# A change to a kernel

A Trainium2 kernel in raw Bass. Each change is traced through the code before it is run; then its result is given, and at the end why.

## The inputs

From the reference program:

~~~python
kernel_name = 'mk_vit_tower_d1_tok_img1024_r4_171a2c'
~~~

The reference program's inputs, by name, type and shape:

~~~text
x: float32 [64, 3, 112, 112]
L0_tok_W: float32 [768, 256]
L0_tok_b: float32 [256]
L0_attn_w_qkv: float32 [256, 768]
L0_attn_w_proj: float32 [256, 256]
L0_attn_b_proj: float32 [256]
L0_ffn_Wr: float32 [8, 256]
L0_ffn_Wqkv: float32 [8, 256, 384]
L0_ffn_Wo: float32 [8, 128, 256]
~~~

## The kernel

This version passes the check below. Parts that the changes do not touch are left out, as marked.

~~~python
from contextlib import ExitStack
import concourse.bass as bass
from concourse import mybir
F32 = mybir.dt.float32
F32R = mybir.dt.float32r
ALU = mybir.AluOpType
ACT = mybir.ActivationFunctionType
AX = mybir.AxisListType.X
P = 128
T = 49
TP = 64
IMGS = 2
PAIRS = 32
D = 256
DC = D // P
KC = 768 // P
PATCH_COLS = IMGS * T
HEADS, HD = 16, 16
HC = HEADS // 2
SC = HC * T
EPS = 1e-5
E, HP, SLOTS = 8, 128, 6
ROT = 32
PS = IMGS * SLOTS
# ... lines 25 to 31 left out
C_ID = 0
C_COS = C_ID + P
C_SIN = C_COS + HD
C_CAUSAL = C_SIN + HD
C_HEAD = C_CAUSAL + T
C_ROT = C_HEAD + HC
C_MASKF = C_ROT + P
C_SLOT = C_MASKF + GS
C_END = C_SLOT + SLOTS
def view(tile, p0, n, off, dims, dtype=None):
    base = tile[p0:p0 + n, bass.ds(off, 1)] if not isinstance(off, int) else tile[p0:p0 + n, off:off + 1]
    if dtype is not None:
        base = base.bitcast(dtype)
    return bass.AP(tensor=base.tensor, offset=base.offset, ap=[list(base.ap[0])] + [list(d) for d in dims])
def wait(eng, sem, value):
    if isinstance(value, int) and value <= 0:
        return
    eng.wait_ge(sem, value)
def pair_loads(u, j):
    return (u // 2 + 1) * 16 if isinstance(u, int) else (u - j) * 8 + 16
def three_passes(w, x):
    return ((w[0], x[0]), (w[1], x[0]), (w[0], x[1]))
def exists(u, n):
    return not isinstance(u, int) or 0 <= u < n
UNROLL = 4
def run_steps(eng, step, first, loop_from, loop_to, last):
    for t in range(first, loop_from):
        step(t, t % 2)
    with eng.Fori(0, (loop_to - loop_from) // UNROLL) as i:
        for j in range(UNROLL):
            step(i * UNROLL + (loop_from + j), j % 2)
    for t in range(loop_to, last):
        step(t, t % 2)
def build_attention(nc, io, h_all, logits, consts):
    with ExitStack() as ctx:
        def sb(name, cols, dtype=F32):
            return ctx.enter_context(nc.sbuf_tensor(name, [P, cols], dtype))
        def parts(name, cols):
            return sb(name + "_hi", cols, F32R), sb(name + "_lo", cols, F32R)
        def sem(name):
            return ctx.enter_context(nc.semaphore(name))
        w_tok = sb("w_tok", KC * D)
        w_tok_parts = parts("w_tok", KC * D)
        w_qkv_parts = parts("w_qkv", DC * 3 * D)
# ... lines 76 to 90 left out
        k_blocks = sb("k_blocks", DC * IMGS * SC)
        scores = sb("scores", HEADS * T)
        probs = [sb(f"probs{j}", HEADS * TP) for j in range(2)]
        probsT = sb("probsT", 2 * 4 * P)
        v_rows = [sb(f"v_rows{j}", D) for j in range(2)]
        v_blocks = sb("v_blocks", IMGS * HC * 2 * HD)
        attnT = sb("attnT", D)
# ... lines 98 to 110 left out
        def bank(name):
            return ctx.enter_context(nc.psum_tensor(name, [P, 512], F32))
        p_h = bank("p_h")
        p_xT = bank("p_xT")
        p_qk = bank("p_qk")
        p_v = bank("p_v")
        p_mix = bank("p_mix")
        p_s = ctx.enter_context(nc.psum_tensor("p_s", [P, 1024], F32))
        p_pT = bank("p_pT")
# ... lines 120 to 126 left out
        pe_h, pe_xT, pe_qk, pe_v, pe_qkT, pe_s, pe_pT, pe_av, pe_proj, pe_x2T, pe_lg = (
            sem(n) for n in ("pe_h", "pe_xT", "pe_qk", "pe_v", "pe_qkT", "pe_s", "pe_pT", "pe_av", "pe_proj",
# ... lines 129 to 131 left out
        act_xT, act_exp, act_v, act_pT, act_av, act_x2T, act_qkT, act_lg, act_vb = (
            sem(n) for n in ("act_xT", "act_exp", "act_v", "act_pT", "act_av", "act_x2T", "act_qkT", "act_lg",
                             "act_vb"))
        dve_mask, dve_max, dve_shift, dve_rope, dve_rot, dve_xn2, dve_xn, dve_sum, dve_inv = (
            sem(n) for n in ("dve_mask", "dve_max", "dve_shift", "dve_rope", "dve_rot", "dve_xn2", "dve_xn", "dve_sum",
# ... lines 137 to 147 left out
        def _(sp):
# ... lines 149 to 160 left out
            sp.dma_start(consts[:], io["consts"]).then_inc(s_w, 16)
# ... lines 162 to 176 left out
        def _(pe):
            ident = consts[:, C_ID:C_ID + P]
            pe.wait_ge(s_zero, N_ZERO)
            def min_pair(n):
                return min(n, PAIRS) if isinstance(n, int) else n
            def embed(u, j):
# ... lines 183 to 185 left out
                for n, (w, x) in enumerate(three_passes(w_tok_parts, patch_parts[j])):
                    if n == 2:
                        wait(pe, pool_plo, u + 1)
                    for c in range(KC):
                        if isinstance(u, int) and u == 0 and n < 2 and c % (KC // W_CUTS) == 0:
# ... lines 191 to 194 left out
            def transpose_rows(src, sem_done):
                for c in range(DC):
                    last = nc.tensor.transpose(p_xT[:, c * P:(c + 1) * P], src[:, c * P:(c + 1) * P], ident)
# ... lines 198 to 202 left out
            def qkv(u):
                wait(pe, act_xT, u + 1)
                wait(pe, dve_rope, 2 * u)
                for n, (w, x) in enumerate(three_passes(w_qkv_parts, xnT_parts)):
                    if n == 2:
                        wait(pe, dve_xlo, u + 1)
                    for c in range(DC):
                        last = nc.tensor.matmul(p_qk[:], x[:, c * P:(c + 1) * P],
# ... lines 211 to 213 left out
                wait(pe, act_av, u - 2)
                for n, (w, x) in enumerate(three_passes(w_qkv_parts, xnT_parts)):
                    for c in range(DC):
                        last = nc.tensor.matmul(p_v[:, 0:D], x[:, c * P:(c + 1) * P],
# ... lines 218 to 220 left out
            def transpose_probs(u, j):
                wait(pe, act_pT, 2 * u)
                wait(pe, act_qkT, min_pair(u + 2))
                for half, dst in enumerate((p_pT, p_mix)):
                    wait(pe, pool_norm, 2 * u + half + 1)
                    for g in range(4):
                        head = 2 * (4 * half + g)
                        last = nc.tensor.transpose(dst[:, g * P:(g + 1) * P],
                                                   probs[j][:, head * TP:(head + 2) * TP], ident)
                    last.then_inc(pe_pT, 1)
            def attend(u):
                wait(pe, act_vb, 4 * (u + 1))
                wait(pe, act_v, min_pair(u + 3))
                for half in range(2):
                    wait(pe, act_pT, 2 * u + half + 1)
                    for b in range(IMGS):
                        for g in range(4):
                            col = D + half * P + b * TP
                            vb = (b * HC + 4 * half + g) * 2 * HD
                            last = nc.tensor.matmul(
                                p_v[32 * g:32 * (g + 1), col:col + TP], v_blocks[:, vb:vb + 2 * HD],
                                probsT[:, (4 * half + g) * P + b * TP:(4 * half + g) * P + (b + 1) * TP],
                                start=True, stop=True)
                last.then_inc(pe_av, 1)
# ... lines 245 to 248 left out
            def project(u):
                wait(pe, act_av, u + 1)
                wait(pe, dve_h, min_pair(u + 5))
                for c in range(DC):
                    last = nc.tensor.matmul(p_h[:, D:2 * D], attnT[:, c * P:(c + 1) * P],
                                            w_proj[:, c * D:(c + 1) * D], start=c == 0, stop=c == DC - 1)
                last.then_inc(pe_proj, 1)
            def route(u):
# ... lines 257 to 259 left out
                for c in range(DC):
                    last = nc.tensor.matmul(p_s[:, SC:SC + E], xn2T[:, c * P:(c + 1) * P],
                                            w_router[:, c * E:(c + 1) * E], start=c == 0, stop=c == DC - 1)
                last.then_inc(pe_lg, 1)
            def transpose_qk(u):
                wait(pe, dve_rot, u + 1)
                wait(pe, act_pT, 2 * (u - 1))
                for c in range(4):
                    last = nc.tensor.transpose(p_mix[:, c * P:(c + 1) * P], qk_rot[:, c * P:(c + 1) * P], ident)
                last.then_inc(pe_qkT, 1)
            def score(u):
                wait(pe, act_qkT, u + 1)
                wait(pe, act_lg, u - 2)
                for c in range(DC):
                    wait(pe, dve_mask, 2 * u - 1 + c)
                    wait(pe, pool_kb, 2 * u + c + 1)
                    for b in range(IMGS):
                        last = nc.tensor.matmul(p_s[b * TP:(b + 1) * TP, c * 512:c * 512 + SC],
                                                qkT[:, c * P + b * TP:c * P + (b + 1) * TP],
                                                k_blocks[:, (c * IMGS + b) * SC:(c * IMGS + b + 1) * SC],
                                                start=True, stop=True)
                    last.then_inc(pe_s, 1)
            def step(t, j):
                if exists(t, PAIRS):
                    first_rows(t, j)
                    if exists(t - 4, PAIRS):
                        route(t - 4)
                if exists(t - 3, PAIRS):
                    project(t - 3)
                if isinstance(t, int) and t >= PAIRS:
                    route(t - 4)
                if exists(t, PAIRS):
                    if isinstance(t, int) and t == 0:
                        pe.wait_ge(act_whi, W_CUTS + 1)
                        pe.wait_ge(dve_wlo, W_CUTS + 1)
                        pe.wait_ge(s_wqkv, 16 * 3)
                    qkv(t)
                if exists(t - 2, PAIRS):
                    transpose_probs(t - 2, j)
                if exists(t - 1, PAIRS):
                    score(t - 1)
                if exists(t - 2, PAIRS):
                    attend(t - 2)
                if exists(t, PAIRS):
                    transpose_qk(t)
                if exists(t - 3, PAIRS):
                    second_rows(t - 3, 1 - j)
                if exists(t + 2, PAIRS):
                    embed(t + 2, j)
            run_steps(pe, step, -2, 6, 30, PAIRS + 4)
        @block.scalar
        def _(act):
            def patches_high(u, j):
                wait(act, s_pat[j], pair_loads(u, j))
                wait(act, pe_h, u - 1)
                nc.scalar.copy(view(patch_parts[j][0], 0, P, 0, [[P, KC], [TP, IMGS], [1, T]]),
                               view(patches[j], 0, P, 0, [[PATCH_COLS, KC], [T, IMGS], [1, T]])
                               ).then_inc(act_phi, 1)
            def step(t, j):
                if exists(t, PAIRS):
                    wait(act, pe_xT, t + 1)
                    wait(act, pe_v, t)
                    wait(act, dve_xlo, t)
                    nc.scalar.copy(xnT_parts[0][:], p_xT[:, 0:D]).then_inc(act_xT, 1)
                if exists(t - 4, PAIRS):
                    wait(act, pe_lg, t - 3)
                    nc.scalar.copy(logits[:, bass.ds((t - 4) * E, E)], p_s[:, SC:SC + E]).then_inc(act_lg, 1)
                if exists(t + 3, PAIRS) and not (isinstance(t, int) and t < -1):
                    patches_high(t + 3, 1 - j)
                if exists(t, PAIRS):
                    wait(act, pe_v, t + 1)
                    nc.scalar.copy(v_rows[j][:], p_v[:, 0:D]).then_inc(act_v, 1)
                if exists(t - 2, PAIRS):
                    for half, src in enumerate((p_pT, p_mix)):
                        wait(act, pe_pT, 2 * (t - 2) + half + 1)
                        nc.scalar.copy(probsT[:, half * 512:(half + 1) * 512], src[:]).then_inc(act_pT, 1)
                    wait(act, pe_av, t - 1)
                    nc.scalar.copy(attnT[:], p_v[:, D:2 * D]).then_inc(act_av, 1)
                if exists(t, PAIRS):
                    wait(act, pe_qkT, t + 1)
                    wait(act, pool_kb, 2 * t)
                    nc.scalar.copy(qkT[:], p_mix[:]).then_inc(act_qkT, 1)
                if exists(t - 3, PAIRS):
                    wait(act, pe_x2T, t - 2)
                    nc.scalar.copy(xn2T[:], p_xT[:, 0:D]).then_inc(act_x2T, 1)
                if exists(t - 1, PAIRS):
                    wait(act, act_v, t)
                    wait(act, pe_av, t - 1)
                    for half in range(2):
                        for b in range(IMGS):
                            nc.scalar.copy(
                                view(v_blocks, TP * half, TP, b * HC * 2 * HD + half * HD, [[2 * HD, HC], [1, HD]]),
                                view(v_rows[1 - j], TP * b, TP, half * HD, [[2 * HD, HC], [1, HD]]),
                            ).then_inc(act_vb, 1)
                    for c in range(DC):
                        wait(act, dve_shift, 2 * (t - 1) + c + 1)
                        wait(act, pe_pT, 2 * (t - 3) + c + 1)
                        nc.scalar.activation(view(probs[1 - j], 0, P, c * HC * TP, [[TP, HC], [1, T]]),
                                             view(scores, 0, P, c * SC, [[T, HC], [1, T]]),
                                             ACT.Exp, scale=float(HD) ** -0.5).then_inc(act_exp, 1)
            act.wait_ge(s_zero, 2)
            patches_high(0, 0)
            for k in range(W_CUTS):
                act.wait_ge(s_wtok[k], 16)
                nc.scalar.copy(a_cut(w_tok_parts[0], k), a_cut(w_tok, k)).then_inc(act_whi, 1)
            act.wait_ge(s_wq, 16)
            nc.scalar.copy(w_qkv_parts[0][:], w_qkv[:]).then_inc(act_whi, 1)
            act.wait_ge(s_zero, 4)
            patches_high(1, 1)
            act.wait_ge(s_clear, 3)
            run_steps(act, step, -2, 6, 26, PAIRS + 4)
        @block.vector
        def _(dve):
            def add_mask(u, c):
                wait(dve, pe_s, 2 * u + c + 1)
                wait(dve, act_exp, 2 * u - 1 + c)
                nc.vector.tensor_tensor(view(scores, 0, P, c * SC, [[T, HC], [1, T]]),
                                        view(p_s, 0, P, c * 512, [[T, HC], [1, T]]),
                                        view(consts, 0, P, C_CAUSAL, [[0, HC], [1, T]]),
                                        ALU.add).then_inc(dve_mask, 1)
            def softmax_max(u):
                wait(dve, dve_mask, 2 * (u + 1))
                nc.vector.tensor_reduce(row_max[:], view(scores, 0, P, 0, [[T, HEADS], [1, T]]), AX,
                                        ALU.max).then_inc(dve_max, 1)
            def subtract_max(u, c):
                wait(dve, dve_max, u + 1)
                s3 = view(scores, 0, P, c * SC, [[T, HC], [1, T]])
                nc.vector.tensor_tensor(s3, s3, view(row_max, 0, P, c * HC, [[1, HC], [0, T]]),
                                        ALU.subtract).then_inc(dve_shift, 1)
            def rope_cos(u):
                wait(dve, pe_qk, u + 1)
                nc.vector.tensor_tensor(view(qk_cos, 0, P, 0, [[HD, 2 * HEADS], [1, HD]]),
                                        view(p_qk, 0, P, 0, [[HD, 2 * HEADS], [1, HD]]),
                                        view(consts, 0, P, C_COS, [[0, 2 * HEADS], [1, HD]]),
                                        ALU.mult).then_inc(dve_rope, 1)
            def rope_sin(u):
                half = HD // 2
                nc.vector.tensor_tensor(view(qk_sin, 0, P, 0, [[HD, 2 * HEADS], [half, 2], [1, half]]),
                                        view(p_qk, 0, P, half, [[HD, 2 * HEADS], [-half, 2], [1, half]]),
                                        view(consts, 0, P, C_SIN, [[0, 2 * HEADS], [half, 2], [1, half]]),
# ... lines 400 to 413 left out
            def step(t, j):
# ... lines 415 to 427 left out
                    nc.vector.bn_aggr(moments2[:], stats2[:]).then_inc(dve_mom2, 1)
                if exists(t, PAIRS):
                    rope_sin(t)
                if exists(t - 3, PAIRS):
                    add_eps(t - 3, moments2, var_eps2, dve_mom2, dve_eps2, pool_rstd2)
                if exists(t, PAIRS):
                    rope_add(t)
                if exists(t - 1, PAIRS):
                    add_mask(t - 1, 0)
                if exists(t - 3, PAIRS):
                    wait(dve, pool_rstd2, t - 2)
                    wait(dve, pe_x2T, t - 4)
                    wait(dve, s_store[1 - j], stored(t - 5, j))
                    normalise(t - 3, xn2[1 - j], moments2, rstd2, dve_xn2)
                if exists(t - 1, PAIRS):
                    add_mask(t - 1, 1)
                    softmax_max(t - 1)
                    subtract_max(t - 1, 0)
                if exists(t + 1, PAIRS):
                    wait(dve, pool_rstd, t + 2)
                    wait(dve, pe_xT, t)
                    normalise(t + 1, xn[1 - j], moments, rstd, dve_xn)
                if exists(t - 1, PAIRS):
                    subtract_max(t - 1, 1)
                if exists(t + 2, PAIRS):
                    h_rows = h_all[:, bass.ds((t + 2) * D, D)]
                    wait(dve, pe_h, t + 3)
                    nc.vector.tensor_tensor(h_rows, p_h[:, 0:D], b_tok[:], ALU.add).then_inc(dve_h, 1)
                if exists(t - 1, PAIRS):
                    for c in range(DC):
                        wait(dve, act_exp, 2 * (t - 1) + c + 1)
                        nc.vector.tensor_reduce(row_sum[:, c * HC:(c + 1) * HC],
                                                view(probs[1 - j], 0, P, c * HC * TP, [[TP, HC], [1, T]]), AX,
                                                ALU.add).then_inc(dve_sum, 1)
                if exists(t + 2, PAIRS):
                    wait(dve, dve_h, t + 3)
                    fence(2)
                    nc.vector.bn_stats(stats[:], h_rows).then_inc(dve_st, 1)
                if exists(t - 1, PAIRS):
                    wait(dve, dve_sum, 2 * t)
                    wait(dve, pool_norm, 2 * (t - 1))
                    nc.vector.reciprocal(row_inv[:], row_sum[:]).then_inc(dve_inv, 1)
                if exists(t + 2, PAIRS):
                    wait(dve, dve_st, t + 3)
                    fence(3)
                    nc.vector.bn_aggr(moments[:], stats[:]).then_inc(dve_mom, 1)
                if exists(t + 1, PAIRS):
                    wait(dve, act_xT, t + 2)
                    wait(dve, pe_v, t + 1)
                    nc.vector.tensor_tensor(xnT_parts[1][:], p_xT[:, 0:D], xnT_parts[0][:].bitcast(F32),
# ... lines 478 to 480 left out
            def stored(u, j):
                if isinstance(u, int):
# ... lines 483 to 494 left out
        def _(pool):
            for tile in patch_parts[0] + patch_parts[1]:
                nc.gpsimd.memset(tile[:].bitcast(F32), 0.0).then_inc(s_zero, 1)
            nc.gpsimd.memset(minus_half[:], -0.5).then_inc(s_zero, 1)
            pool.wait_ge(s_zero, N_ZERO)
            def patches_low(u, j):
                wait(pool, act_phi, u + 1)
                wait(pool, pe_h, u - 1)
                cols = [[P, KC], [TP, IMGS], [1, T]]
                nc.gpsimd.tensor_tensor(view(patch_parts[j][1], 0, P, 0, cols),
                                        view(patches[j], 0, P, 0, [[PATCH_COLS, KC], [T, IMGS], [1, T]]),
                                        view(patch_parts[j][0], 0, P, 0, cols, F32), ALU.subtract).then_inc(pool_plo, 1)
            def inverse_std(u, ve, rs, s_eps, s_rstd, s_used):
                wait(pool, s_eps, u + 1)
                wait(pool, s_used, u)
                nc.gpsimd.tensor_tensor(rs[:], ve[:], minus_half[:], ALU.pow).then_inc(s_rstd, 1)
            def step(t, j):
                if exists(t, PAIRS):
                    wait(pool, dve_xn, t + 1)
                    h_rows = h_all[:, bass.ds(t * D, D)]
                    nc.gpsimd.tensor_tensor(h_rows, h_rows, b_proj[:], ALU.add).then_inc(pool_bias, 1)
                if exists(t - 3, PAIRS):
                    inverse_std(t - 3, var_eps2, rstd2, dve_eps2, pool_rstd2, dve_xn2)
                if exists(t + 1, PAIRS):
                    inverse_std(t + 1, var_eps, rstd, dve_eps, pool_rstd, dve_xn)
                if exists(t + 3, PAIRS) and not (isinstance(t, int) and t < -1):
                    patches_low(t + 3, 1 - j)
                if exists(t, PAIRS):
                    wait(pool, act_qkT, t + 1)
                    wait(pool, pe_s, 2 * t)
                    for c in range(DC):
                        nc.gpsimd.tensor_tensor(
                            view(k_blocks, 0, P, c * IMGS * SC, [[SC, IMGS], [T, HC], [1, T]]),
                            view(qkT, 0, P, (DC + c) * P, [[TP, IMGS], [0, HC], [1, T]]),
                            view(consts, 0, P, C_HEAD, [[0, IMGS], [1, HC], [0, T]]),
                            ALU.mult).then_inc(pool_kb, 1)
                if exists(t - 1, PAIRS):
                    wait(pool, dve_inv, t)
                    for c in range(DC):
                        pr = view(probs[1 - j], 0, P, c * HC * TP, [[TP, HC], [1, T]])
                        nc.gpsimd.tensor_tensor(pr, pr, view(row_inv, 0, P, c * HC, [[1, HC], [0, T]]),
                                                ALU.mult).then_inc(pool_norm, 1)
            for tile in (v_blocks, probs[0], probs[1]):
                nc.gpsimd.memset(tile[:], 0.0).then_inc(s_clear, 1)
            patches_low(0, 0)
            patches_low(1, 1)
            pool.wait_ge(s_w, 16 * 2)
            pool.wait_ge(s_wqkv, 16 * 3)
            run_steps(pool, step, -2, 6, 26, PAIRS + 3)
def build_routing(nc, io, logits, consts, expert_weights, chosen_gate, slot_parts, slot_angles):
    with ExitStack() as ctx:
        def sb(name, cols, rows=P):
            return ctx.enter_context(nc.sbuf_tensor(name, [rows, cols], F32))
        def sem(name):
            return ctx.enter_context(nc.semaphore(name))
        HALVES = 2
        HALF = PAIRS // HALVES
        SETS = HALVES * IMGS
# ... lines 553 to 557 left out
        gate_rows = sb("gate_rows", SETS * TP)
        code_rows = sb("code_rows", SETS * TP)
        code_cols = sb("code_cols", PAIRS * E)
        top8 = sb("top8", SETS * 8)
        above = sb("above", SETS * T)
        ties = sb("ties", SETS * T)
        tie_rank = sb("tie_rank", SETS * T)
        taken = sb("taken", SETS * T)
        order = sb("order", SETS * T)
        room = sb("room", SETS)
        zeros = sb("zeros", T)
        rows = [sb(f"rows{j}", QUAD * D) for j in range(RING)]
        p_rows = ctx.enter_context(nc.psum_tensor("p_rows", [P, 512], F32))
        p_cols = ctx.enter_context(nc.psum_tensor("p_cols", [P, 512], F32))
        banks = [[ctx.enter_context(nc.psum_tensor(f"p_g{j}{c}", [P, 512], F32)) for c in range(DC + 1)]
# ... lines 573 to 580 left out
        def _(sp):
            def load(q, j):
                wait(sp, g_mm, q - RING + 1)
                sp.dma_start(rows[j][:].rearrange("p (q n) -> p q n", q=QUAD),
                             io["xn2_dram"][bass.ds(q * QUAD, QUAD)].rearrange("q p n -> p q n")
                             ).then_inc(g_in[j], 16)
            for q in range(RING):
                load(q, q)
            for e in range(2):
                load_expert_qkv(sp, io, expert_weights, e)
                load_expert_out(sp, io, expert_weights, e)
            for q in range(RING, NQ):
                load(q, q % RING)
        @block.tensor
        def _(pe):
            ident = consts[:, C_ID:C_ID + P]
            pe.wait_ge(r_gate, 1)
            for h in range(HALVES):
                last = nc.tensor.transpose(p_rows[:, h * P:(h + 1) * P],
                                           gates[:, h * HALF * E:(h + 1) * HALF * E], ident)
            last.then_inc(r_rowsT, 1)
            pe.wait_ge(r_code, 1)
            for h in range(HALVES):
                last = nc.tensor.transpose(p_cols[:, h * P:(h + 1) * P], code_rows[:, h * P:(h + 1) * P], ident)
            last.then_inc(r_codeT, 1)
            def gather(q, k, first):
                pe.wait_ge(g_in[k], 16 if first else 32)
                pe.wait_ge(r_chosen, IMGS * (k // 2 + (1 if first else 1 + PARTS // 2)))
                wait(pe, g_dve, (q - 1) * (DC + 1))
                for n in range(QUAD):
                    for c in range(DC):
                        nc.tensor.matmul(banks[k % 2][c][:, n * E * PS:(n + 1) * E * PS],
                                         rows[k][:, n * D + c * P:n * D + (c + 1) * P],
                                         chosen[:, bass.ds(q * QC + n * E * PS, E * PS)], start=True, stop=True)
                nc.tensor.matmul(banks[k % 2][DC][:, 0:QC], consts[:, C_ROT:C_ROT + P],
                                 chosen[:, bass.ds(q * QC, QC)], start=True, stop=True).then_inc(g_mm, 1)
            for q in range(RING):
                gather(q, q, True)
            for q in range(RING, NQ):
                gather(q, q % RING, False)
        def by_expert(dst, base, q, dtype=None):
            return view(dst, 0, P, q * (QUAD * PS) + base, [[PS, QUAD], [NS, E], [1, PS]], dtype)
        def by_pair(src):
            return view(src, 0, P, 0, [[E * PS, QUAD], [PS, E], [1, PS]])
        @block.scalar
        def _(act):
            nc.scalar.activation(gates[:], logits[:], ACT.Exp, scale=-1.0).then_inc(r_exp, 1)
            expert_weights_high(nc, act, expert_weights, 0)
            with act.Fori(0, NQ // 2) as i:
                for j in range(2):
                    q = i * 2 + j
                    act.wait_ge(g_mm, q + 1)
                    for c in range(DC):
                        nc.scalar.copy(by_expert(slot_parts[0], c * E * NS, q),
                                       by_pair(banks[j][c])).then_inc(g_act, 1)
        @block.vector
        def _(dve):
            dve.wait_ge(r_exp, 1)
            nc.vector.tensor_scalar(gates[:], gates[:], 1.0, None, ALU.add).then_inc(r_one, 1)
            dve.wait_ge(r_one, 1)
            nc.vector.reciprocal(gates[:], gates[:]).then_inc(r_gate, 1)
            dve.wait_ge(r_rowsT, 1)
            nc.vector.tensor_copy(gate_rows[:], p_rows[:, 0:SETS * TP]).then_inc(r_rows, 1)
# ... lines 644 to 652 left out
            def every(tile, pitch=T):
                return view(tile, 0, P, 0, [[pitch, SETS], [1, T]])
            def a_set(tile, k, pitch=T):
                return tile[:, k * pitch:k * pitch + T]
            def per_set(tile, off, pitch):
                return view(tile, 0, P, off, [[pitch, SETS], [0, T]])
            cut = per_set(top8, SLOTS - 1, 8)
            settle(*[nc.vector.max(top8[:, k * 8:(k + 1) * 8], a_set(gate_rows, k, TP)) for k in range(SETS)])
            settle(nc.vector.tensor_tensor(every(above), every(gate_rows, TP), cut, ALU.is_gt),
                   nc.vector.tensor_tensor(every(ties), every(gate_rows, TP), cut, ALU.is_equal))
# ... lines 663 to 665 left out
            settle(nc.vector.tensor_scalar(room[:], room[:], -1.0, float(SLOTS), ALU.mult, ALU.add))
# ... lines 667 to 671 left out
            nc.vector.tensor_tensor(every(code_rows, TP), every(order), every(taken), ALU.mult).then_inc(r_code, 1)
# ... lines 673 to 677 left out
            for part in range(PARTS):
                for b in range(IMGS):
                    nc.vector.tensor_tensor(
                        view(chosen, b * TP, TP, part * n * PS + b * SLOTS, [[PS, n], [1, SLOTS]]),
                        view(code_cols, b * TP, TP, part * n, [[1, n], [0, SLOTS]]),
                        view(consts, b * TP, TP, C_SLOT, [[0, n], [1, SLOTS]]),
                        ALU.is_equal).then_inc(r_chosen, 1)
            with dve.Fori(0, NQ // 2) as i:
                for j in range(2):
                    q = i * 2 + j
                    dve.wait_ge(g_mm, q + 1)
                    nc.vector.tensor_copy(by_expert(slot_angles, 0, q), by_pair(banks[j][DC])).then_inc(g_dve, 1)
                    for c in range(DC):
                        dve.wait_ge(g_act, q * DC + c + 1)
                        nc.vector.tensor_tensor(by_expert(slot_parts[1], c * E * NS, q), by_pair(banks[j][c]),
# ... lines 693 to 695 left out
        def _(pool):
# ... lines 697 to 699 left out
            pool.wait_ge(r_chosen, IMGS * PARTS)
# ... lines 701 to 704 left out
class ExpertWeights:
    def __init__(self, nc, ctx):
        def sb(name, cols, dtype=F32):
            return ctx.enter_context(nc.sbuf_tensor(name, [P, cols], dtype))
# ... lines 709 to 716 left out
def expert_weights_high(nc, act, weights, e):
    act.wait_ge(weights.qkv_in[e % 2], 16 * (e // 2 + 1))
    nc.scalar.copy(weights.high[e % 2][:], weights.qkv[e % 2][:]).then_inc(weights.high_made, 1)
# ... lines 720 to 728 left out
def build_experts(nc, io, consts, weights, slot_parts, slot_angles, slot_out):
    with ExitStack() as ctx:
        def sb(name, cols, rows=P):
            return ctx.enter_context(nc.sbuf_tensor(name, [rows, cols], F32))
        def sem(name):
            return ctx.enter_context(nc.semaphore(name))
# ... lines 735 to 746 left out
        p_qk = ctx.enter_context(nc.psum_tensor("p_qke", [P, 1024], F32))
        p_v, p_s, p_aT, p_av = (ctx.enter_context(nc.psum_tensor(n, [P, 512], F32))
# ... lines 749 to 760 left out
        def _(sp):
# ... lines 762 to 767 left out
        def _(pe):
            ident = consts[:, C_ID:C_ID + P]
            def transpose_attention(u):
                wait(pe, d_norm, u + 1)
                wait(pe, a_aT, u)
                for g in range(NG):
                    last = nc.tensor.transpose(p_aT[0:GS, g * GS:(g + 1) * GS],
                                               a_e[:, g * GS:(g + 1) * GS], ident[0:GS, 0:GS])
                last.then_inc(m_aT, 1)
            def queries_keys(u, j):
# ... lines 778 to 782 left out
                for k in range(2):
                    for n, (w, x) in enumerate(three_passes((weights.high[j], weights.low[j]), slot_parts)):
                        for c in range(DC):
                            last = nc.tensor.matmul(p_qk[:, k * 512:k * 512 + NS],
# ... lines 787 to 790 left out
            def values(u, j):
                wait(pe, a_v, u)
                for g in range(NG):
                    for n, (w, x) in enumerate(three_passes((weights.high[j], weights.low[j]), slot_parts)):
                        for c in range(DC):
                            x0 = (c * E + u) * NS + g * GS
                            last = nc.tensor.matmul(p_v[0:GS, g * HP:(g + 1) * HP], x[:, x0:x0 + GS],
# ... lines 798 to 800 left out
            def scores(u, j):
# ... lines 802 to 808 left out
            def attend(u):
                wait(pe, a_aT, u + 1)
                wait(pe, a_v, u + 1)
                wait(pe, a_av, u)
                for g in range(NG):
                    last = nc.tensor.matmul(p_av[:, g * GS:(g + 1) * GS], v[u % 4][:, g * HP:(g + 1) * HP],
                                            aT[:, g * GS:(g + 1) * GS], start=True, stop=True)
                last.then_inc(m_av, 1)
            def project(u):
                wait(pe, a_av, u + 1)
                wait(pe, weights.out_in[u % 4], 16 * (u // 4 + 1))
                wait(pe, a_o, DC * u)
                for c in range(DC):
                    last = nc.tensor.matmul(p_o[:, c * 512:c * 512 + NS], wo_e[u % 4][:, c * P:(c + 1) * P],
                                            avT[:], start=True, stop=True)
                last.then_inc(m_o, 1)
            def step(t, j):
                if exists(t, E):
                    queries_keys(t, j)
                if exists(t - 2, E):
                    transpose_attention(t - 2)
                if exists(t - 1, E):
                    scores(t - 1, 1 - j)
                if exists(t - 2, E):
                    attend(t - 2)
                if exists(t, E):
                    values(t, j)
                if exists(t - 2, E):
                    project(t - 2)
            run(pe, step)
        def leave(copy, u, c):
            return copy(view(slot_out, 0, P, (c * E + u) * PS, [[DC * E * PS, PAIRS], [1, PS]]),
                        view(p_o, 0, P, c * 512, [[PS, PAIRS], [1, PS]]))
        @block.scalar
        def _(act):
            def step(t, j):
                if exists(t + 1, E):
                    wait(act, m_v, t)
                    expert_weights_high(nc, act, weights, t + 1)
                if exists(t - 2, E):
                    wait(act, m_aT, t - 1)
                    nc.scalar.copy(aT[:], p_aT[0:GS, 0:NG * GS]).then_inc(a_aT, 1)
                if exists(t, E):
                    wait(act, m_qk, t + 1)
                    wait(act, m_s, t - 1)
                    nc.scalar.copy(view(qk[j], 2 * ROT, P - 2 * ROT, 0, [[NS, 2], [1, NS]]),
                                   view(p_qk, 2 * ROT, P - 2 * ROT, 0, [[512, 2], [1, NS]])).then_inc(a_rest, 1)
                if exists(t - 2, E):
                    wait(act, m_av, t - 1)
                    nc.scalar.copy(avT[:], p_av[:, 0:NS]).then_inc(a_av, 1)
                if exists(t - 1, E):
                    wait(act, d_shift, t)
                    wait(act, m_aT, t - 1)
                    nc.scalar.activation(a_e[:], s_e[:], ACT.Exp, scale=float(HP) ** -0.5).then_inc(a_exp, 1)
                if exists(t, E):
                    wait(act, m_v, t + 1)
                    nc.scalar.copy(v[t % 4][:], p_v[0:GS, :]).then_inc(a_v, 1)
                if exists(t - 2, E):
                    wait(act, m_o, t - 1)
                    for c in range(DC):
                        leave(nc.scalar.copy, t - 2, c).then_inc(a_o, 1)
            run(act, step)
        @block.vector
        def _(dve):
            def times_cosines(t):
                nc.vector.tensor_tensor(view(straight, 0, 2 * ROT, 0, [[NS, 2], [1, NS]]),
                                        view(p_qk, 0, 2 * ROT, 0, [[512, 2], [1, NS]]),
                                        view(slot_angles, 0, 2 * ROT, t * NS, [[0, 2], [1, NS]]),
                                        ALU.mult).then_inc(d_rope, 2)
            def step(t, j):
                if exists(t, E):
                    wait(dve, m_qk, t + 1)
                    wait(dve, g_s, t)
                    for lo, hi in ((0, ROT), (ROT, 0)):
                        nc.vector.tensor_tensor(view(turned, lo, ROT, 0, [[NS, 2], [1, NS]]),
                                                view(p_qk, hi, ROT, 0, [[512, 2], [1, NS]]),
# ... lines 885 to 888 left out
                if exists(t - 1, E):
# ... lines 890 to 892 left out
                    nc.vector.tensor_tensor(view(s_e, 0, GS, 0, [[GS, NG], [1, GS]]),
                                            view(p_s, 0, GS, 0, [[GS, NG], [1, GS]]),
                                            view(consts, 0, GS, C_MASKF, [[0, NG], [1, GS]]),
# ... lines 896 to 916 left out
        def _(pool):
# ... lines 918 to 926 left out
def build_scatter(nc, io, consts, h_all, slot_out, chosen_gate):
    with ExitStack() as ctx:
        def sb(name, cols, rows=P):
            return ctx.enter_context(nc.sbuf_tensor(name, [rows, cols], F32))
        def sem(name):
            return ctx.enter_context(nc.semaphore(name))
# ... lines 933 to 938 left out
        p_f = [ctx.enter_context(nc.psum_tensor(f"p_f{j}", [P, 512], F32)) for j in range(2)]
# ... lines 940 to 944 left out
        def _(sp):
            def store(q, j):
                wait(sp, c_fin, (q + 1) * QUAD)
                for b in range(IMGS):
                    sp.dma_start(io["out"][bass.ds(q * QUAD, QUAD), b].rearrange("q t n -> t q n"),
                                 final[j][b * TP:b * TP + T, :].rearrange("t (q n) -> t q n", q=QUAD)
# ... lines 951 to 954 left out
            for j in range(2):
                sp.wait_ge(c_out[j], 16 * IMGS * NQ // 2)
# ... lines 957 to 963 left out
                        q = i * 2 + j
                        body(q, j, k, q * QUAD + k)
        @block.tensor
        def _(pe):
            ident = consts[:, C_ID:C_ID + P]
            def scatter(u, k):
                wait(pe, c_back, u + 1)
                wait(pe, c_fin, u - 1)
                nc.tensor.matmul(p_f[k % 2][:, 0:D], back[k % 2][:, DC * P:], back[k % 2][:, 0:D],
                                 start=True, stop=True).then_inc(c_mm, 1)
            def body(q, j, k, u):
                if k == 0:
                    wait(pe, c_in, (q + 1) * 2)
                wait(pe, c_back, u - 1)
                for c in range(DC):
                    nc.tensor.transpose(p_t[k % 2][0:ES, c * P:(c + 1) * P],
                                        outs[j][:, (k * DC + c) * ES:(k * DC + c + 1) * ES], ident)
                nc.tensor.transpose(p_t[k % 2][0:ES, DC * P:DC * P + P], gts[j][:, k * ES:(k + 1) * ES],
                                    ident).then_inc(c_T, 1)
                if not (isinstance(u, int) and u == 0):
                    scatter(u - 1, k - 1)
            quads(pe, body)
            scatter(PAIRS - 1, QUAD - 1)
        @block.scalar
        def _(act):
            def body(q, j, k, u):
                wait(act, c_T, u + 1)
                wait(act, c_mm, u - 1)
                nc.scalar.copy(back[k % 2][:], p_t[k % 2][0:ES, 0:DC * P + P]).then_inc(c_back, 1)
            quads(act, body)
        @block.vector
        def _(dve):
            def fetch(q, j):
                wait(dve, c_T, (q - 1) * QUAD)
                nc.vector.tensor_copy(outs[j][:], slot_out[:, bass.ds(q * (QUAD * DC * ES), QUAD * DC * ES)]
                                      ).then_inc(c_in, 1)
                nc.vector.tensor_copy(gts[j][:], chosen_gate[:, bass.ds(q * (QUAD * ES), QUAD * ES)]
                                      ).then_inc(c_in, 1)
            def body(q, j, k, u, ahead=True):
                if k == 1 and ahead:
                    fetch(q + 1, 1 - j)
                wait(dve, c_mm, u + 1)
                if k == 0:
                    wait(dve, c_out[j], (q - j) * 16)
                nc.vector.tensor_tensor(final[j][:, k * D:(k + 1) * D], p_f[k % 2][:, 0:D],
# ... lines 1009 to 1021 left out
def build(nc, io):
    with ExitStack() as ctx:
        def sb(name, cols, dtype=F32):
            return ctx.enter_context(nc.sbuf_tensor(name, [P, cols], dtype))
        consts = sb("consts", C_END)
        h_all = sb("h_all", PAIRS * D)
        logits = sb("logits", PAIRS * E)
        build_attention(nc, io, h_all, logits, consts)
# ... lines 1030 to 1033 left out
        build_routing(nc, io, logits, consts, weights, chosen_gate, slot_parts, slot_angles)
        slot_out = sb("slot_out", PAIRS * DC * E * PS)
        build_experts(nc, io, consts, weights, slot_parts, slot_angles, slot_out)
        build_scatter(nc, io, consts, h_all, slot_out, chosen_gate)
def constants():
# ... lines 1039 to 1041 left out
    tok = (row % TP).astype(np.float32)
    c[:, C_ID:C_ID + P] = np.eye(P)
    inv = np.float32(1.0) / np.power(np.float32(10000.0), np.arange(0, HD, 2, dtype=np.float32) / np.float32(HD))
    ang = tok[:, None] * inv.astype(np.float32)[None]
    c[:, C_COS:C_COS + HD] = np.tile(np.cos(ang), 2)
    c[:, C_SIN:C_SIN + HD] = np.concatenate([-np.sin(ang), np.sin(ang)], 1)
    c[:, C_CAUSAL:C_CAUSAL + T] = np.where(np.arange(T)[None] <= (row % TP)[:, None], 0.0, NEG)
    c[:, C_HEAD:C_HEAD + HC] = (row // HD)[:, None] == np.arange(HC)[None]
# ... lines 1050 to 1057 left out
def kernel(x, L0_tok_W, L0_tok_b, L0_attn_w_qkv, L0_attn_w_proj, L0_attn_b_proj, L0_ffn_Wr, L0_ffn_Wqkv, L0_ffn_Wo):
# ... lines 1059 to 1062 left out
    xs = np.asarray(x).reshape(PAIRS, IMGS, 3, 7, 16, 7, 16).transpose(0, 2, 4, 6, 1, 3, 5)
    xs = xs.reshape(PAIRS, KC, P, PATCH_COLS).transpose(0, 2, 1, 3).reshape(PAIRS, P, KC * PATCH_COLS)
    router = np.asarray(L0_ffn_Wr).T.reshape(DC, P, E).transpose(1, 0, 2).reshape(P, DC * E)
    arrays = {"patchesT": xs, "routerT": router, "consts": constants(), "L0_tok_W": L0_tok_W, "L0_tok_b": L0_tok_b,
# ... lines 1067 to 1072 left out
    out = nc.dram_tensor("out_rows", (PAIRS, IMGS, T, D), F32, kind="ExternalOutput").ap()
# ... lines 1074 to 1076 left out
    return r.results[0]["out_rows"].reshape(PAIRS * IMGS, T, D)
~~~

## The check

Each version is built for the chip and then run in the instruction-level simulator with its race detector on. The run must end, and the outputs must be finite and agree with the reference within bounds. A version can fail by a data race, a semaphore race, a deadlock, NaN or inf, wrong values, a read of memory that it has not written, or a refusal by the build. The simulator fills memory that was never written with NaN and refuses most reads of bytes that still belong to an earlier tile.

## Change 1, to the kernel above

~~~diff
--- before.py
+++ after.py
@@ -298,14 +298,14 @@
                     transpose_probs(t - 2, j)
                 if exists(t - 1, PAIRS):
                     score(t - 1)
-                if exists(t - 2, PAIRS):
-                    attend(t - 2)
                 if exists(t, PAIRS):
                     transpose_qk(t)
                 if exists(t - 3, PAIRS):
                     second_rows(t - 3, 1 - j)
                 if exists(t + 2, PAIRS):
                     embed(t + 2, j)
+                if exists(t - 2, PAIRS):
+                    attend(t - 2)
             run_steps(pe, step, -2, 6, 30, PAIRS + 4)
         @block.scalar
         def _(act):
@@ -315,6 +315,12 @@
                 nc.scalar.copy(view(patch_parts[j][0], 0, P, 0, [[P, KC], [TP, IMGS], [1, T]]),
                                view(patches[j], 0, P, 0, [[PATCH_COLS, KC], [T, IMGS], [1, T]])
                                ).then_inc(act_phi, 1)
+            def exponentials(u, j, c):
+                wait(act, dve_shift, 2 * u + c + 1)
+                wait(act, pe_pT, 2 * (u - 2) + c + 1)
+                nc.scalar.activation(view(probs[j], 0, P, c * HC * TP, [[TP, HC], [1, T]]),
+                                     view(scores, 0, P, c * SC, [[T, HC], [1, T]]),
+                                     ACT.Exp, scale=float(HD) ** -0.5).then_inc(act_exp, 1)
             def step(t, j):
                 if exists(t, PAIRS):
                     wait(act, pe_xT, t + 1)
@@ -324,6 +330,15 @@
                 if exists(t - 4, PAIRS):
                     wait(act, pe_lg, t - 3)
                     nc.scalar.copy(logits[:, bass.ds((t - 4) * E, E)], p_s[:, SC:SC + E]).then_inc(act_lg, 1)
+                if exists(t - 2, PAIRS):
+                    wait(act, act_v, t - 1)
+                    wait(act, pe_av, t - 2)
+                    for half in range(2):
+                        for b in range(IMGS):
+                            nc.scalar.copy(
+                                view(v_blocks, TP * half, TP, b * HC * 2 * HD + half * HD, [[2 * HD, HC], [1, HD]]),
+                                view(v_rows[j], TP * b, TP, half * HD, [[2 * HD, HC], [1, HD]]),
+                            ).then_inc(act_vb, 1)
                 if exists(t + 3, PAIRS) and not (isinstance(t, int) and t < -1):
                     patches_high(t + 3, 1 - j)
                 if exists(t, PAIRS):
@@ -333,8 +348,6 @@
                     for half, src in enumerate((p_pT, p_mix)):
                         wait(act, pe_pT, 2 * (t - 2) + half + 1)
                         nc.scalar.copy(probsT[:, half * 512:(half + 1) * 512], src[:]).then_inc(act_pT, 1)
-                    wait(act, pe_av, t - 1)
-                    nc.scalar.copy(attnT[:], p_v[:, D:2 * D]).then_inc(act_av, 1)
                 if exists(t, PAIRS):
                     wait(act, pe_qkT, t + 1)
                     wait(act, pool_kb, 2 * t)
@@ -343,20 +356,12 @@
                     wait(act, pe_x2T, t - 2)
                     nc.scalar.copy(xn2T[:], p_xT[:, 0:D]).then_inc(act_x2T, 1)
                 if exists(t - 1, PAIRS):
-                    wait(act, act_v, t)
+                    exponentials(t - 1, 1 - j, 0)
+                if exists(t - 2, PAIRS):
                     wait(act, pe_av, t - 1)
-                    for half in range(2):
-                        for b in range(IMGS):
-                            nc.scalar.copy(
-                                view(v_blocks, TP * half, TP, b * HC * 2 * HD + half * HD, [[2 * HD, HC], [1, HD]]),
-                                view(v_rows[1 - j], TP * b, TP, half * HD, [[2 * HD, HC], [1, HD]]),
-                            ).then_inc(act_vb, 1)
-                    for c in range(DC):
-                        wait(act, dve_shift, 2 * (t - 1) + c + 1)
-                        wait(act, pe_pT, 2 * (t - 3) + c + 1)
-                        nc.scalar.activation(view(probs[1 - j], 0, P, c * HC * TP, [[TP, HC], [1, T]]),
-                                             view(scores, 0, P, c * SC, [[T, HC], [1, T]]),
-                                             ACT.Exp, scale=float(HD) ** -0.5).then_inc(act_exp, 1)
+                    nc.scalar.copy(attnT[:], p_v[:, D:2 * D]).then_inc(act_av, 1)
+                if exists(t - 1, PAIRS):
+                    exponentials(t - 1, 1 - j, 1)
             act.wait_ge(s_zero, 2)
             patches_high(0, 0)
             for k in range(W_CUTS):
@@ -447,12 +452,12 @@
                     wait(dve, pool_rstd, t + 2)
                     wait(dve, pe_xT, t)
                     normalise(t + 1, xn[1 - j], moments, rstd, dve_xn)
-                if exists(t - 1, PAIRS):
-                    subtract_max(t - 1, 1)
                 if exists(t + 2, PAIRS):
                     h_rows = h_all[:, bass.ds((t + 2) * D, D)]
                     wait(dve, pe_h, t + 3)
                     nc.vector.tensor_tensor(h_rows, p_h[:, 0:D], b_tok[:], ALU.add).then_inc(dve_h, 1)
+                if exists(t - 1, PAIRS):
+                    subtract_max(t - 1, 1)
                 if exists(t - 1, PAIRS):
                     for c in range(DC):
                         wait(dve, act_exp, 2 * (t - 1) + c + 1)
@@ -517,8 +522,6 @@
                     inverse_std(t - 3, var_eps2, rstd2, dve_eps2, pool_rstd2, dve_xn2)
                 if exists(t + 1, PAIRS):
                     inverse_std(t + 1, var_eps, rstd, dve_eps, pool_rstd, dve_xn)
-                if exists(t + 3, PAIRS) and not (isinstance(t, int) and t < -1):
-                    patches_low(t + 3, 1 - j)
                 if exists(t, PAIRS):
                     wait(pool, act_qkT, t + 1)
                     wait(pool, pe_s, 2 * t)
@@ -528,6 +531,8 @@
                             view(qkT, 0, P, (DC + c) * P, [[TP, IMGS], [0, HC], [1, T]]),
                             view(consts, 0, P, C_HEAD, [[0, IMGS], [1, HC], [0, T]]),
                             ALU.mult).then_inc(pool_kb, 1)
+                if exists(t + 3, PAIRS) and not (isinstance(t, int) and t < -1):
+                    patches_low(t + 3, 1 - j)
                 if exists(t - 1, PAIRS):
                     wait(pool, dve_inv, t)
                     for c in range(DC):
~~~

### Trace

1. Hunks in order.
 - PE `step`: `attend(t-2)` moves behind `transpose_qk(t)`, `second_rows(t-3)` and `embed(t+2)` (p_v, probsT, v_blocks, pe_av).
 - ACT: the helper `exponentials(u, j, c)` is added (scores, probs, act_exp).
 - ACT: the v_blocks copies of `t-2` go behind the logits copy, reading `v_rows[j]`; before, they were for `t-1` at the end of the step.
 - ACT: attnT moves from behind the probsT copies to between the two exponentials (act_av).
 - DVE: the h add (p_h, dve_h) goes ahead of `subtract_max(t-1, 1)`.
 - Pool: `patches_low(t+3)` goes behind k_blocks (pool_plo, pool_kb).

2. Parity and read-before-write for v_blocks. `v_rows[j]` is written in step u with u's parity, and u = t-2 has the parity of t, so `v_rows[j]` names the right tile. At t=2, `wait(act, act_v, 1)` covers v_rows(0), and pe_av >= 0 is skipped. At t=16, act_v >= 15 covers v_rows(14), and pe_av >= 14 means attend(13) has finished reading v_blocks. At t=33, act_v >= 32 and pe_av >= 31 cover u=31. The cleared zeros come from Pool, and `act.wait_ge(s_clear, 3)` stands before the steps.

3. Is `v_rows[j]` overwritten too soon? In step t the four copies read `v_rows[j]` for t-2, then `nc.scalar.copy(v_rows[j][:], p_v[:, 0:D])` writes value t into the same tile. No wait on act_vb stands between. This is write-after-read on one engine; the Trainium skill's ScalarE queue is strict FIFO, and the measured same-engine staleness concerns a read after a write. The old order had the same kind of pair: reads in step t, a write in step t+1 behind pe_xT and pe_v, neither of which observed act_vb of that pair, because attend(t-1) follows qkv(t+1). So the checker already accepts this kind of pair. In addition, `patches_high` and the pe_v wait lie between. A small residue of doubt stays.

4. attend's operands. `act_vb >= 4*(t-1)` needs exactly the copies of u=0..t-2, and ACT issues the last four of those early in step t. It can no longer be met a step in advance, but ACT reaches them after the xT and logits copies, whose producers `first_rows(t)` and `route(t-4)` come earlier on PE. In steps t >= 32, `project` precedes `route`; project(t-3) needs act_av t-2 from ACT step t-1, so that holds too.

5. Is probsT overwritten while attend(t-3) reads it? ACT's copy waits for pe_pT 2(t-2)+1 from transpose_probs(t-2), which PE issues after attend(t-3), now the last work of step t-1. Matmuls complete in program order, so this is closed.

6. The p_v bank.
 - attend(t-2) writes columns 256.. and waits for act_v min(t+1, 32), so the ACT read of columns 0..255 is over.
 - qkv(t+1) writes p_v after `wait(pe, act_av, u - 2)`, which is act_av >= t-1, so attnT(t-2) has been read.
 - ACT's attnT read waits for pe_av t-1. PE's next p_v write needs act_av. No collision window remains.

7. attnT itself. attnT(t-2) overwrites what project(t-3) reads; pe_av t-1 is signalled by a matmul behind project(t-3) on PE. project(t-2) in step t+1 waits for act_av t-1. Both directions hold.

8. p_mix. transpose_qk(t) waits for `act_pT, 2*(t-1)`, so both probsT copies of t-2 are over. It no longer follows attend, but attend does not touch p_mix. qkT(t) is written after pe_qkT t+1, hence after score(t-1), and after pool_kb 2t, hence after Pool read qkT(t-1).

9. The exponentials. `exponentials(t-1, 1-j, c)` expands to waits dve_shift 2(t-1)+c+1 and pe_pT 2(t-3)+c+1, identical to the removed block, with the same tiles and scale. The act_exp order c=0, c=1 is kept, so add_mask's `act_exp, 2*u-1+c` still names the right increment.

10. Is there a cycle through the new ACT order? In step t, ACT passes exp c0 after DVE's subtract c0, then waits for pe_av t-1. PE must first pass second_rows(t-3) and embed(t+2).
 - second_rows needs xn2(t-3), which DVE makes before subtract c0. Its own wait lines are left out.
 - embed(t+2) needs pool_plo t+3 from Pool step t-1 and act_phi from ACT step t-1.
 - attend needs act_vb, act_v and act_pT, all issued earlier in ACT step t.

 So pe_av arrives without exp c1. DVE subtract c1 now waits behind pe_h t+3, from embed(t+2), which precedes attend; exp c1 then proceeds. DVE's row_sum c=1 waits for exp c1, and nothing in PE step t depends on row_sum(t-1). The end of DVE step t waits for act_xT t+2, reached after ACT finishes step t and PE starts step t+1. No cycle.

11. Pool. k_blocks(t) waits for act_qkT t+1, which needs probsT(t-2), hence pool_norm from Pool step t-1: available. patches_low(t+3) then waits for act_phi t+4 (ACT step t, before qkT) and pe_h t+2 (embed(t+1), PE step t-1). Its consumer embed(t+3) is in step t+1. The norm(t-1) behind it feeds transpose_probs in step t+1. At t=-1, k_blocks is absent and patches_low(2) waits for pe_h 1, from embed(0) in PE step -2.

12. Patch reuse. patches_high(u) overwrites the high part after pe_h u-1; embed(u-2) had waited for pool_plo u-1, so Pool's later read of that high part is covered. The load queue's waits on `patches` are left out; act_phi and pool_plo keep their meanings.

13. DVE. The h add writes h_all(t+2) and reads p_h; project(t-2) waits for dve_h min(t+3, 32) before reusing that bank. bn_stats still waits for dve_h t+3. `fence(2)` and `fence(3)` are defined in left-out lines, so whether they count the instructions between cannot be read. subtract c=1 touches other bytes than stats and keeps its dve_max wait. row_sum waits for act_exp 2t-1 and 2t, which follow the matching shifts.

14. Tails. ACT's loop covers 6..25, five trips of four, then 26..35. t=32 does v_blocks(30), exp(31, 0), attnT(30), exp(31, 1). t=33 does v_blocks(31), probsT(31), xn2T(30), then attnT(31). PE at t=33 does transpose_probs(31), second_rows(30), attend(31): pe_x2T 31 precedes pe_av 32, the order in which ACT asks. No PE consumer lacks a producer.

15. Weighing. No shape, bank or count changes, and every moved read keeps a guard. The riskiest new access is the early overwrite of `v_rows[j]` in step 3, closed by ScalarE's strict FIFO; for v_blocks it is `wait(act, pe_av, t - 2)`. The hidden fence and second_rows lines leave some doubt. The forecast is that the run ends with correct outputs.

Verdict before the run: it passes the check (chance of passing: 88 in 100).

### Result

The version failed with a data race.

~~~text
RaceCondition: Single-core race (core 0)
WRITE(v_rows0) without proper synchronization with prior op READ(v_rows0) which is Activation instruction #18, but this WRITE is only synchronized with Activation instructions through #17.
Prior Instruction I-1535 : ACT TensorCopy wait:S[act_v]>=1 out=[dt.float32@v_blocks_set:[[512, 64], [32, 8], [1, 16]]] in=[dt.float32@v_rows0_set:[[256, 64], [32, 8], [1, 16]]]  update:S[act_vb]++1
Current Instruction I-1543 : ACT TensorCopy wait:S[pe_v]>=3 out=[dt.float32@v_rows0_set:[[256, 128], [1, 256]]] in=[dt.float32@p_v_set:[[512, 128], [1, 256]]]  update:S[act_v]++1
~~~

## Trying a fix

The printed WRITE, I-1543, waits for pe_v >= 3, so it is the ACT copy of p_v into `v_rows[j]` at t=2. The prior READ, I-1535, waits for act_v >= 1: the first v_blocks copy of u=0, Activation instruction #18. Coverage ends at #17, likely the xnT copy just before it. Before the change, the copies for t-2 ran in step t-1, ahead of that step-t xnT copy; qkv(t) waits for its act_xT t+1, so pe_v t+1 covered them. The moved copies now follow act_xT, and trace step 3 missed that chain: queue order does not replace it. A repair must supply completion of all four reads. Waiting for act_vb 4*(t-1) does this and keeps the new order. The other printed moves keep counted guards.

~~~diff
--- before.py
+++ after.py
@@ -344,4 +344,5 @@
                 if exists(t, PAIRS):
                     wait(act, pe_v, t + 1)
+                    wait(act, act_vb, 4 * (t - 1))
                     nc.scalar.copy(v_rows[j][:], p_v[:, 0:D]).then_inc(act_v, 1)
                 if exists(t - 2, PAIRS):
~~~

After the copies of u=t-2, act_vb totals 4*(t-1), so the wait is exact: 4 at t=2 and 120 at t=31. At t=0 and t=1 it is skipped. ACT issued all counted increments earlier in the step, and their waits do not need the new v_rows value, so no cycle is added. The left-out fence, embed and second_rows lines could still hide a second fault, but the printed guards of the other moves hold. Chance of passing: 88 in 100.

The patched version passed the check.

The run confirms that waiting for `act_vb` removes the reported race and that no second fault shows; it did not run on a chip. The wait cures the fault and keeps every move. It gives up ScalarE running from the v_blocks copies into the overwrite without waiting for their completion. Placing those copies ahead of the xnT copy of step t would be another cure, untested. That `qkv` raises `pe_v` rests on left-out lines. Of the increments that the new wait counts, only the last four are issued earlier in the same step; the rest come from earlier steps, so the argument against a cycle still holds.

## Why change 1 failed

The deciding rule comes from the message: on ScalarE, an overwrite needs a wait or an explicit drain that covers the engine's own earlier read, directly or through another engine.

Harm on a chip is unclear. The Trainium skill's PSUM page calls ScalarE's queue strict FIFO, which makes a late read unlikely. The same-engine staleness that its VectorE page reports as measured is read-after-write.

The trace in hindsight. Step 3 found the exact pair and dismissed it: "neither of which observed act_vb of that pair", so "the checker already accepts this kind of pair". It looked only for a direct wait on `act_vb` and for `attend`, and stopped before following `pe_v` back through `qkv` to `act_xT`. The two orders were therefore not the same kind of pair.

Step 3 also took strict FIFO as closing the pair, though that orders the queue and the checker wants a wait chain. `patches_high` between them waits for `pe_h` and proves nothing about the reads. Step 15 repeated the closure for the riskiest access, and its "every moved read keeps a guard" is false: the moved reads of `v_rows[j]` lost theirs. The patched version keeps the moves, and its pass agrees with step 10, which found no cycle.

To carry over. When reads move across another instruction on their engine, trace the later overwrite's wait back through the other engine to the exact instruction it proves finished, and check that the moved reads do not come after that instruction; if they do, give the overwrite a wait that counts them, or place them ahead of it again. ScalarE's FIFO order alone does not satisfy this checker.
